# A change to a kernel

A Trainium2 kernel in Tile for eight cores. Each change is traced through the code before it is run; then its result is given, and at the end why.

## The reference

~~~python
import numpy as np
import jax
import jax.numpy as jnp
def _softmax(x, axis=-1):
    return jax.nn.softmax(x, axis=axis)
def _gelu(x):
    return jax.nn.gelu(x, approximate=True)
def _silu(x):
    return jax.nn.silu(x)
def _sigmoid(x):
    return jax.nn.sigmoid(x)
def _layernorm(x, axis=-1, eps=1e-05):
    m = jnp.mean(x, axis=axis, keepdims=True)
    v = jnp.var(x, axis=axis, keepdims=True)
    return (x - m) / jnp.sqrt(v + eps)
def _scatter_add(tgt, idx, src, axis=0):
    return tgt.at[idx].add(src)
def _segment_sum(src, seg, n):
    return jax.ops.segment_sum(src, seg, n)
kernel_name = 'mk_vit_tower_d1_tok_img2048_r4_a6f3b7'
def setup_float32(seed: int=0):
    np.random.seed(seed)
    _w = jnp.asarray
    def _rec_inputs():
        import jax
        import jax.numpy as jnp
        _rk = jax.random.key(0)
        x = -0.00286756 + 0.998052 * jax.random.normal(jax.random.fold_in(_rk, 1), (16, 192, 64, 2), jnp.float32)
        return x
    x = _rec_inputs()
    def _L0_tok_setup():
        import jax, jax.numpy as jnp
        import numpy as np
        H = 192
        N = 64
        CH = 1
        NSSM = 192
        L_VAL = 512
        key = jax.random.key(0)
        k_dt, k_C = jax.random.split(key, 2)
        log_dt = np.log(0.001) + jax.random.uniform(k_dt, (H,), dtype=jnp.float32) * (np.log(0.1) - np.log(0.001))
        B_ri = jnp.concatenate([jnp.ones((NSSM, N, 1), jnp.float32), jnp.zeros((NSSM, N, 1), jnp.float32)], axis=-1)
        inv_A_real = jnp.full((NSSM, N), np.log(0.5), dtype=jnp.float32)
        A_imag = jnp.tile(np.pi * jnp.arange(N, dtype=jnp.float32)[None, :], (NSSM, 1))
        C_ri = jax.random.normal(k_C, (CH, H, N, 2), dtype=jnp.float32)
        return {'log_dt': log_dt, 'B_ri': B_ri, 'inv_A_real': inv_A_real, 'A_imag': A_imag, 'C_ri': C_ri, 'L': L_VAL}
    _L0_tok_all = _L0_tok_setup()
    _L0_tok_in = {k: v for k, v in _L0_tok_all.items() if k in ('log_dt', 'B_ri', 'inv_A_real', 'A_imag')}
    del _L0_tok_all
    def _L0_attn_setup():
        import jax, jax.numpy as jnp
        import numpy as np
        B, S, HID = (1, 1024, 512)
        NH, NKV, D = (16, 4, 128)
        QPG = NH // NKV
        GROUP = (QPG + 2) * D
        TOTAL = NKV * GROUP
        key = jax.random.key(0)
        k0, k1, k2 = jax.random.split(key, 3)
        x = jax.random.normal(k0, (B, S, HID), dtype=jnp.float32)
        weight_qkv = jax.random.normal(k1, (TOTAL, HID), dtype=jnp.float32) * 0.02
        weight_proj = jax.random.normal(k2, (HID, NH * D), dtype=jnp.float32) * 0.02
        return {'x': x, 'weight_qkv': weight_qkv, 'weight_proj': weight_proj}
    _L0_attn_all = _L0_attn_setup()
    _L0_attn_in = {k: v for k, v in _L0_attn_all.items() if k in ('weight_qkv', 'weight_proj')}
    del _L0_attn_all
    def _L0_ffn_setup():
        import jax, jax.numpy as jnp
        import numpy as np
        TOP_K = 8
        key = jax.random.key(0)
        k1, k2, k3 = jax.random.split(key, 3)
        B, S, H, E = (4, 1024, 512, 64)
        hidden_states = jax.random.normal(k1, (B, S, H), dtype=jnp.float32)
        router_weight = jax.random.normal(k2, (E, H), dtype=jnp.float32)
        router_bias = jnp.zeros((E,), dtype=jnp.float32)
        expert_bias = jax.random.normal(k3, (E, H), dtype=jnp.float32) * 0.1
        return {'hidden_states': hidden_states, 'router_weight': router_weight, 'router_bias': router_bias, 'expert_bias': expert_bias}
    _L0_ffn_all = _L0_ffn_setup()
    _L0_ffn_in = {k: v for k, v in _L0_ffn_all.items() if k in ('router_weight', 'router_bias', 'expert_bias')}
    del _L0_ffn_all
    return {'x': x, 'L0_tok_log_dt': _L0_tok_in['log_dt'], 'L0_tok_B_ri': _L0_tok_in['B_ri'], 'L0_tok_inv_A_real': _L0_tok_in['inv_A_real'], 'L0_tok_A_imag': _L0_tok_in['A_imag'], 'L0_attn_weight_qkv': _L0_attn_in['weight_qkv'], 'L0_attn_weight_proj': _L0_attn_in['weight_proj'], 'L0_ffn_router_weight': _L0_ffn_in['router_weight'], 'L0_ffn_router_bias': _L0_ffn_in['router_bias'], 'L0_ffn_expert_bias': _L0_ffn_in['expert_bias']}
def reference_float32(x, L0_tok_log_dt, L0_tok_B_ri, L0_tok_inv_A_real, L0_tok_A_imag, L0_attn_weight_qkv, L0_attn_weight_proj, L0_ffn_router_weight, L0_ffn_router_bias, L0_ffn_expert_bias):
    import jax
    import jax.numpy as jnp
    def _L0_tok_ref(log_dt, B_ri, inv_A_real, A_imag, C_ri, L):
        import jax, jax.numpy as jnp
        import numpy as np
        H = 192
        N = 64
        CH = 1
        NSSM = 192
        L_VAL = 512
        dt = jnp.exp(log_dt)
        A = -jnp.exp(inv_A_real) + 1j * A_imag
        rep = H // A.shape[0]
        A = jnp.tile(A, (rep, 1))
        B = B_ri[..., 0] + 1j * B_ri[..., 1]
        B = jnp.tile(B, (rep, 1))[None]
        C = C_ri[..., 0] + 1j * C_ri[..., 1]
        C = (B[:, None, :, :] * C).reshape(-1, H, N)
        dtA = A * dt[:, None]
        C = C * (jnp.exp(dtA) - 1.0) / A
        ell = jnp.arange(L, dtype=jnp.float32)
        V = jnp.exp(dtA[:, :, None] * ell)
        K = 2.0 * jnp.einsum('chn,hnl->chl', C, V).real
        return K.astype(jnp.float32)
    def _L0_attn_ref(x, weight_qkv, weight_proj):
        import jax, jax.numpy as jnp
        import numpy as np
        B, S, HID = (1, 1024, 512)
        NH, NKV, D = (16, 4, 128)
        QPG = NH // NKV
        GROUP = (QPG + 2) * D
        TOTAL = NKV * GROUP
        b, s, _ = x.shape
        qkv = jnp.einsum('bsh,ph->bsp', x, weight_qkv).reshape(b, s, NKV, GROUP)
        q = qkv[..., :QPG * D].reshape(b, s, NKV, QPG, D)
        k = qkv[..., QPG * D:(QPG + 1) * D]
        v = qkv[..., (QPG + 1) * D:]
        scale = 1.0 / jnp.sqrt(jnp.float32(D))
        scores = jnp.einsum('bsgqd,btgd->bgqst', q, k) * scale
        causal = jnp.tril(jnp.ones((s, s), dtype=bool))
        scores = jnp.where(causal, scores, jnp.finfo(scores.dtype).min)
        attn = jax.nn.softmax(scores, axis=-1)
        out = jnp.einsum('bgqst,btgd->bsgqd', attn, v)
        out = out.reshape(b, s, NH * D)
        return jnp.einsum('bse,he->bsh', out, weight_proj)
    def _L0_ffn_ref(hidden_states, router_weight, router_bias, expert_bias):
        import jax, jax.numpy as jnp
        import numpy as np
        TOP_K = 8
        B, S, H = hidden_states.shape
        flat = hidden_states.reshape(B * S, H)
        logits = jnp.einsum('th,eh->te', flat, router_weight) + router_bias
        scores = jax.nn.softmax(logits, axis=-1)
        topk_w, topk_idx = jax.lax.top_k(scores, TOP_K)
        gathered_bias = expert_bias[topk_idx]
        out = flat * jnp.sum(topk_w, axis=-1, keepdims=True) + jnp.einsum('tk,tkh->th', topk_w, gathered_bias)
        return out.reshape(B, S, H)
    h = _L0_tok_ref(L0_tok_log_dt, L0_tok_B_ri, L0_tok_inv_A_real, L0_tok_A_imag, x, 512)
    h = h + _L0_attn_ref(_layernorm(h, axis=-1), L0_attn_weight_qkv, L0_attn_weight_proj)
    h = h + _L0_ffn_ref(_layernorm(h, axis=-1), L0_ffn_router_weight, L0_ffn_router_bias, L0_ffn_expert_bias)
    return h
_drawn_inputs = setup_float32
def setup_float32(seed=0):
    import zlib
    import numpy as np
    out = dict(_drawn_inputs(seed))
    spreads = {'L0_tok_inv_A_real': (-0.6931471824645996, 0.2), 'L0_ffn_router_bias': (0.0, 2.0)}
    factors = {}
    for name, (base, spread) in spreads.items():
        noise = np.random.default_rng([zlib.crc32(name.encode()), seed]).standard_normal(out[name].shape)
        drawn = base * np.exp(spread * noise) if base else spread * noise
        out[name] = jnp.asarray(drawn.astype(out[name].dtype))
    for name, factor in factors.items():
        out[name] = (out[name] * factor).astype(out[name].dtype)
    return out
def setup_inputs():
    return {k: jnp.asarray(v).astype(jnp.bfloat16) for k, v in setup_float32(0).items()}
def reference(**inputs):
    out = reference_float32(**{k: v.astype(jnp.float32) for k, v in inputs.items()})
    return jax.tree.map(lambda v: v.astype(jnp.bfloat16), out)
~~~

## The kernel

This version passes the check below. Parts that the changes do not touch are left out, as marked.

~~~python
import math
from contextlib import ExitStack
import ml_dtypes
import numpy as np
from concourse import mybir
from concourse.kernels.custom_comms.mesh import tile_mesh_alltoall_device, tile_mesh_allgather_device
F32 = mybir.dt.float32
I32 = mybir.dt.int32
I16 = mybir.dt.int16
BF16 = mybir.dt.bfloat16
ACT = mybir.ActivationFunctionType
ALU = mybir.AluOpType
AX = mybir.AxisListType
NCORE = 8
B, H, N, L = 16, 192, 64, 512
HL = H // NCORE
CB = B // NCORE
TOK = CB * H
NA = L // 128
NH, NKV, D = 16, 4, 128
E_ = 64
GROUPS = [list(range(8))]
TWO_PI = 2.0 * math.pi
SIN_SCALE = TWO_PI * (1.0 - 1e-6) / 65536.0
NEG = -1.0e30
EPS = 1e-5
def input_shard_spec():
    ax = ("core_a", "core_b", "hbm")
    return {
        "x": (None, ax, None, None),
        "L0_tok_log_dt": (ax,),
        "L0_tok_B_ri": (ax, None, None),
        "L0_tok_inv_A_real": (ax, None),
        "L0_tok_A_imag": (ax, None),
        "L0_attn_weight_qkv": (ax, None),
        "L0_attn_weight_proj": (None, ax),
    }
NW = HL * 128
NG = 2 * HL * NA
B1, B0 = 8, 16
HM = 16
NM = HM * (B1 + B0)
ND = (HL - HM) * 128
KF, KR = 100, 56
MAGIC = 12582912.0
MAGIC_TURN = MAGIC * 65536.0
def _tables():
    bf = ml_dtypes.bfloat16
    df = np.zeros((KF, NW + NG), np.float32)
    dr = np.zeros((KR, NM + NG + ND), np.float32)
    for h in range(HL):
        for piece in range(3):
            row = 32 * piece + h
            df[row, NG + h * 128 : NG + (h + 1) * 128] = np.arange(128) - 64
            for g in range(2):
                o = g * HL * NA + h * NA
                df[row, o : o + NA] = 128.0 * np.arange(NA) + 64
        for piece in range(2):
            row = 32 * piece + h
            if h < HM:
                dr[row, h * B1 : (h + 1) * B1] = B0 * np.arange(B1)
                o = HM * B1 + h * B0
                dr[row, o : o + B0] = np.arange(B0)
            else:
                o = NM + NG + (h - HM) * 128
                dr[row, o : o + 128] = np.arange(128)
            for g in range(2):
                o = g * HL * NA + h * NA
                dr[row, NM + o : NM + o + NA] = 128.0 * np.arange(NA)
    df[96, NG:] = 1.0
    df[97, : HL * NA] = 1.0
    df[98, HL * NA : NG] = 1.0
    df[99, NG:] = 1.0
    off = np.zeros((128, 128), np.float32)
    q = 16384.0
    off[96, 0::2] = q
    off[97, 0::2], off[97, 1::2] = q, -q
    off[98, :] = 2 * q
    off[99] = MAGIC
    swap = np.zeros((128, 128), np.float32)
    swap[np.arange(128), np.arange(128) ^ 1] = 1.0
    ident = np.eye(128, dtype=np.float32)
    i = np.arange(128)
    mask0 = np.where(i[None, :] <= i[:, None], 0.0, NEG)
    mask1 = np.where(np.arange(64)[None, :] <= (i % 64)[:, None], 0.0, NEG)
    consts = np.concatenate([ident, off, swap, mask0, mask1], axis=1)
    return df.astype(bf), dr.astype(bf), consts.astype(bf)
def kernel(tc, ins, outs):
    nc = tc.nc
    out = outs[0]
    df_np, dr_np, consts_np = _tables()
    df_d = nc.inline_tensor(df_np)
    dr_d = nc.inline_tensor(dr_np)
    consts_d = nc.inline_tensor(consts_np)
    x, log_dt, B_ri = ins["x"], ins["L0_tok_log_dt"], ins["L0_tok_B_ri"]
    invA, A_im = ins["L0_tok_inv_A_real"], ins["L0_tok_A_imag"]
    wqkv, wproj = ins["L0_attn_weight_qkv"], ins["L0_attn_weight_proj"]
    wr, rb, eb = ins["L0_ffn_router_weight"], ins["L0_ffn_router_bias"], ins["L0_ffn_expert_bias"]
    V, G, A, T = nc.vector, nc.gpsimd, nc.scalar, nc.tensor
    with ExitStack() as st:
        const = st.enter_context(tc.tile_pool(name="const", bufs=1))
        big = st.enter_context(tc.tile_pool(name="big", bufs=1))
        psum = st.enter_context(tc.psum_pool(name="psum", bufs=1))
# ... lines 104 to 110 stand in the diff
        bri = ssm.tile([HL, N, 2], BF16, name="bri")
        cst = const.tile([128, 576], BF16, name="cst")
        df = ssm.tile([KF, NW + NG], BF16, name="df")
        dr = ssm.tile([KR, NM + NG + ND], BF16, name="dr")
        xin = ssm.tile([128, 3, N * 2], BF16, name="xin")
        wq_nat = ssm.tile([128, 3, 512], BF16, name="wq_nat")
        wp_nat = const.tile([128, 4, 256], BF16, name="wp_nat")
        wr_nat = const.tile([E_, 512], BF16, name="wr_nat")
        rb_t = const.tile([1, E_], BF16, name="rb_t")
        eb_t = const.tile([E_ + 1, 512], BF16, name="eb_t")
        nc.sync.dma_start(out=inv_b[:], in_=invA[:, :])
        A.dma_start(out=ldt_b[:], in_=log_dt[:].unsqueeze(1))
        nc.sync.dma_start(out=aim_b[:], in_=A_im[:, :])
        A.dma_start(out=cst[:, 0:256], in_=consts_d[:, 0:256])
        nc.sync.dma_start(out=dr[:], in_=dr_d[:, :])
        A.dma_start(out=bri[:], in_=B_ri[:, :, :])
        nc.sync.dma_start(out=df[:, 0:1216], in_=df_d[:, 0:1216])
        nc.sync.dma_start(out=wq_nat[:], in_=wqkv[:, :].rearrange("(j p) f -> p j f", p=128))
        nc.sync.dma_start(
            out=xin[:],
            in_=x[:, :, :, :].rearrange("c h n r -> (c h) (n r)").rearrange("(j p) f -> p j f", p=128),
        )
        nc.sync.dma_start(out=df[:, 1216:], in_=df_d[:, 1216:])
        nc.sync.dma_start(out=cst[:, 256:], in_=consts_d[:, 256:])
        nc.sync.dma_start(out=wp_nat[:], in_=wproj[:, :].rearrange("(m p) e -> p m e", p=128))
        nc.sync.dma_start(out=wr_nat[:], in_=wr[:, :])
        nc.sync.dma_start(out=rb_t[:], in_=rb[:].unsqueeze(0))
        nc.sync.dma_start(out=eb_t[0:E_], in_=eb[:, :])
        ident = cst[:, 0:128]
        swap = cst[:, 256:384]
        mask0 = cst[:, 384:512]
        mask1 = cst[:, 512:576]
        epst = const.tile([128, 1], F32, name="epst")
        G.memset(epst[:], EPS)
        lr = ssm.tile([KR, 128], BF16, name="lr")
        G.memset(lr[:], 0.0)
        onesd = const.tile([128, 128], BF16, name="onesd")
        G.memset(onesd[:], 1.0 / L)
        ones = const.tile([1, 128], BF16, name="ones")
        G.memset(ones[:], 1.0)
        order = tc.manual_schedule(
            engines={mybir.EngineType.PE, mybir.EngineType.DVE, mybir.EngineType.Activation, mybir.EngineType.Pool}
        )
        order.__enter__()
        warm = ssm.tile([1, 1], F32, name="warm")
        A.activation(warm[:], epst[0:1], ACT.Exp)
        P2 = [HL, N, 2]
        def flat(t):
            return t.rearrange("h n r -> h (n r)")
        def two(ap):
            return ap.unsqueeze(2).broadcast_to(P2)
        dt = ssm.tile([HL, 1], F32, name="dt")
        A.activation(dt[:], ldt_b[:], ACT.Exp)
        eA = ssm.tile(P2, F32, name="eA")
        A.activation(eA[:], two(inv_b[:]), ACT.Exp)
        par = ssm.tile([HL, 5, N, 2], BF16, name="par")
        V.tensor_copy(par[:, 0], ldt_b[:].unsqueeze(2).broadcast_to(P2))
        V.tensor_copy(par[:, 1], two(inv_b[:]))
        V.tensor_copy(par[:, 2, :, 0], aim_b[:])
        V.tensor_scalar(par[:, 2, :, 1], aim_b[:], -1.0, None, op0=ALU.mult)
        lf = ssm.tile([128, 128], BF16, name="lf")
        V.tensor_copy(lf[:], cst[:, 128:256])
        f, fr, re = (ssm.tile(P2, F32, name=n) for n in ("f", "fr", "re"))
        V.tensor_scalar(re[:], eA[:], dt[:], -1.0, op0=ALU.mult, op1=ALU.mult)
        V.tensor_scalar(f[:], two(aim_b[:]), dt[:], 65536.0 / TWO_PI, op0=ALU.mult, op1=ALU.mult)
        rrem = ssm.tile(P2, F32, name="rrem")
        G.tensor_copy(lr[0:HL], flat(re[:]))
        G.tensor_tensor(flat(rrem[:]), flat(re[:]), lr[0:HL], op=ALU.subtract)
        G.tensor_copy(lr[32 : 32 + HL], flat(rrem[:]))
        G.tensor_copy(par[:, 3], two(bri[:, :, 0]))
        G.tensor_copy(par[:, 4, :, 0], bri[:, :, 1])
        G.tensor_scalar(par[:, 4, :, 1], bri[:, :, 1], -1.0, 1.0, op0=ALU.mult, op1=ALU.mult)
        V.tensor_scalar(fr[:], f[:], MAGIC_TURN, MAGIC_TURN, op0=ALU.add, op1=ALU.subtract)
        V.tensor_tensor(fr[:], f[:], fr[:], op=ALU.subtract)
        rem = fr
        for piece in range(3):
            view = lf[32 * piece : 32 * piece + HL, :]
            V.tensor_copy(view, flat(rem[:]))
            if piece < 2:
                nxt = ssm.tile(P2, F32, name=f"rem{piece}")
                V.tensor_tensor(flat(nxt[:]), flat(rem[:]), view, op=ALU.subtract)
                rem = nxt
        prT = ps([128, 5, HL], BF16, "o", "prT")
        for j in range(5):
            T.transpose(prT[:, j], flat(par[:, j]), ident[:HL, :HL])
# ... lines 196 to 198 left out
        A.activation(dtT[:], prT[:, 0], ACT.Exp)
        A.activation(eAT[:], prT[:, 1], ACT.Exp)
# ... lines 201 to 204 left out
        V.tensor_tensor(reT[:], eAT[:], dtT[:], op=ALU.mult)
        V.scalar_tensor_tensor(yi[:, 0], aimT, 65536.0 / TWO_PI, dtT[:], op0=ALU.mult, op1=ALU.mult)
        V.scalar_tensor_tensor(yi[:, 1], aimT, 32768.0 / TWO_PI, dtT[:], op0=ALU.mult, op1=ALU.mult)
        th = small("th")
        A.activation(th[:], reT[:], ACT.Tanh, scale=-0.5)
        den, a2 = small("den"), small("a2")
        G.tensor_tensor(den[:], eAT[:], eAT[:], op=ALU.mult)
        G.tensor_tensor(a2[:], aimT, aimT, op=ALU.mult)
        G.tensor_tensor(den[:], den[:], a2[:], op=ALU.add)
# ... lines 214 to 217 left out
        for o, n, dst in (
# ... lines 219 to 222 left out
        ):
            pr = ps([128, 512], F32, "q", "pr")
            T.matmul(pr[:, :n], lr[:], dr[:, o : o + n], start=True, stop=True)
            A.activation(dst, pr[:, :n], ACT.Exp)
        m1 = mm[:, 0 : HM * B1].rearrange("p (h b) -> p h b", h=HM)
        m0 = mm[:, HM * B1 :].rearrange("p (h b) -> p h b", h=HM)
        for i in range(4):
            hs = slice(4 * i, 4 * i + 4)
            G.tensor_tensor(
# ... lines 232 to 234 left out
                op=ALU.mult,
# ... lines 236 to 240 left out
        def phase(o, n):
            pf = ps([128, 512], F32, "s", "pf")
            T.matmul(pf[:, :n], lf[0:KF, :], df[:, o : o + n], start=True, stop=True)
            return pf
        def sine(i):
            pf = phase(NG + i * 512, 512)
            A.activation(sn[:, i * 512 : (i + 1) * 512], low16(pf[:]), ACT.Sin, scale=SIN_SCALE)
        def weight(eng, i):
            s = slice(i * 512, (i + 1) * 512)
            eng.tensor_tensor(wst[:, s], magf[:, s], sn[:, s], op=ALU.mult)
# ... lines 251 to 253 left out
        A.preload_act_table(ACT.Sin)
        syh = small("syh", 2)
        A.activation(
# ... lines 257 to 262 left out
        A.activation(gsin[:], low16(ti[:]), ACT.Sin, scale=SIN_SCALE)
        sine(0)
        wq_mine = ssm.tile([128, NA, 384], BF16, name="wq_mine")
        for half in range(2):
            tp = ps([128, 2, 512], BF16, "t", "tp")
            for k in range(2):
                for j in range(3):
                    a = half * 2 + k
                    T.transpose(tp[:, k, j * 128 : (j + 1) * 128], wq_nat[:, j, a * 128 : (a + 1) * 128], ident)
            V.tensor_copy(wq_mine[:, half * 2 : half * 2 + 2], tp[:, :, 0:384])
        wqT = big.tile([128, NCORE, NA, 384], BF16, name="wqT")
        tile_mesh_allgather_device(
            tc,
            wqT[:].rearrange("p r a e -> p r (a e)"),
# ... lines 277 to 282 left out
        ct = ps([128, 3, 128], BF16, "o", "ct")
        for j in range(3):
            T.transpose(ct[:, j, :], xin[:, j], ident)
        A.copy(cT[0][:].rearrange("p c h -> p (c h)"), ct[:].rearrange("p j q -> p (j q)"))
        weight(G, 0)
        weight(G, 1)
        ct1 = ps([128, B, HL], F32, "o", "ct1")
        T.matmul(ct1[:], swap, cT[0][:], start=True, stop=True)
        for i in range(2, 6):
            sine(i)
            if i == 3:
                A.copy(cT[1][:], ct1[:])
        A.preload_act_table_set("natural_log_exp_and_others")
        p, s2, t0 = small("p"), small("s2"), small("t0")
        sy, sh = syh[:, 0], syh[:, 1]
        V.tensor_scalar(p[:], th[:], 1.0, None, op0=ALU.add)
        V.scalar_tensor_tensor(den[:], th[:], 1.0, den[:], op0=ALU.subtract, op1=ALU.mult)
        V.reciprocal(den[:], den[:])
# ... lines 301 to 303 left out
        ma, mb, pp, bb, qq = small("ma", 2), small("mb", 2), small("pp", 2), small("bb", 2), small("qq", 2)
        V.scalar_tensor_tensor(bb[:], bT, 2.0, b2(den[:]), op0=ALU.mult, op1=ALU.mult)
        V.scalar_tensor_tensor(s2[:], sh, 2.0, sh, op0=ALU.mult, op1=ALU.mult)
        V.tensor_tensor(e1[:, 1], p[:], sy, op=ALU.mult)
        V.tensor_tensor(t0[:], s2[:], p[:], op=ALU.mult)
        gs = ssm.tile([128, 2, HL, NA], F32, name="gs")
        V.tensor_tensor(gs[:].rearrange("p g h a -> p (g h a)"), gmag[:], gsin[:], op=ALU.mult)
        V.scalar_tensor_tensor(e1[:, 0], th[:], 2.0, t0[:], op0=ALU.mult, op1=ALU.subtract)
        V.tensor_tensor(ma[:], e1[:], b2(eAT[:]), op=ALU.mult)
        V.tensor_tensor(mb[:], e1[:], b2(aimT), op=ALU.mult)
        V.tensor_tensor(pp[:, 0], ma[:, 0], mb[:, 1], op=ALU.subtract)
        V.tensor_tensor(pp[:, 1], mb[:, 0], ma[:, 1], op=ALU.add)
        V.tensor_tensor(ma[:], pp[:], b2(bb[:, 0]), op=ALU.mult)
        V.tensor_tensor(mb[:], pp[:], b2(bb[:, 1]), op=ALU.mult)
        V.tensor_tensor(qq[:, 0], ma[:, 0], mb[:, 1], op=ALU.subtract)
        V.tensor_tensor(qq[:, 1], mb[:, 0], ma[:, 1], op=ALU.add)
        xr = ssm.tile([128, 2, HL, NA], F32, name="xr")
        xi = ssm.tile([128, 2, HL, NA], F32, name="xi")
        g12 = ssm.tile([128, 2, HL, NA], F32, name="g12")
        for dst, k in ((xr, 0), (xi, 1)):
            V.tensor_tensor(
                dst[:],
                gs[:],
                qq[:, k].unsqueeze(1).unsqueeze(3).broadcast_to([128, 2, HL, NA]),
                op=ALU.mult,
            )
        V.tensor_tensor(g12[:, 0], xr[:, 0], xi[:, 1], op=ALU.add)
        V.tensor_tensor(g12[:, 1], xr[:, 1], xi[:, 0], op=ALU.subtract)
        u = ssm.tile([128, 2, HL, NA, B], BF16, name="u")
        def outer(eng, hg, r):
            hs = slice(hg * 8, hg * 8 + 8)
            cv = cT[r][:, :, hs].rearrange("p c h -> p h c").unsqueeze(2).broadcast_to([128, 8, NA, B])
            gv = g12[:, r, hs].unsqueeze(3).broadcast_to([128, 8, NA, B])
            eng.tensor_tensor(u[:, r, hs], cv, gv, op=ALU.mult)
        snd_h = big.tile([128, B, NA, HL], BF16, name="snd_h")
        snd_x = big.tile([128, B, NA, HL], BF16, name="snd_x")
        sq = ssm.tile([128, 3, B, NA, 8], BF16, name="sq")
        def ssm_heads(hg):
            kp = ps([128, 8, NA, B], F32, "o", "kp")
            for h8 in range(8):
                h = hg * 8 + h8
                for r in range(2):
                    T.matmul(
                        kp[:, h8].rearrange("p a c -> p (a c)"),
                        wst[:, h * 128 : (h + 1) * 128],
                        u[:, r, h].rearrange("p a c -> p (a c)"),
                        start=r == 0,
                        stop=r == 1,
                    )
            hv = snd_h[:, :, :, hg * 8 : hg * 8 + 8]
            A.copy(hv.rearrange("p c a h -> p a c h"), kp[:].rearrange("p h a c -> p a c h"))
            if hg < 2:
                A.activation(sq[:, hg].rearrange("p c a h -> p a c h"), kp[:].rearrange("p h a c -> p a c h"), ACT.Square)
            else:
                V.tensor_tensor(sq[:, hg], hv, hv, op=ALU.mult)
            return hv
        def norm_stats(hg, hv):
            stt = ps([128, 2, B, 8], F32, "q", "stt")
            for k, src in enumerate((hv, sq[:, hg])):
                for a in range(NA):
                    T.matmul(stt[:, k], onesd[:], src[:, :, a], start=a == 0, stop=a == NA - 1)
            m2, mub, var, rstd = (
                ssm.tile([128, B, 8], d, tag=n, bufs=2, name=n) for n, d in (("m2", F32), ("mub", BF16), ("var", F32), ("rstd", BF16))
            )
            A.activation(m2[:], stt[:, 0], ACT.Square)
            V.tensor_copy(mub[:], stt[:, 0])
            V.tensor_tensor(var[:], stt[:, 1], m2[:], op=ALU.subtract)
            A.activation(var[:], var[:], ACT.Ln, bias=epst[:])
            A.activation(rstd[:], var[:], ACT.Exp, scale=-0.5)
            xv = snd_x[:, :, :, hg * 8 : hg * 8 + 8]
            V.tensor_tensor(xv, hv, mub[:].unsqueeze(2).broadcast_to([128, B, NA, 8]), op=ALU.subtract)
            return xv, rstd
        def normalise(xv, rstd):
            V.tensor_tensor(xv, xv, rstd[:].unsqueeze(2).broadcast_to([128, B, NA, 8]), op=ALU.mult)
        outer(V, 0, 0)
        outer(G, 0, 1)
        outer(G, 2, 0)
        weight(V, 2)
        outer(V, 1, 0)
        outer(V, 1, 1)
        weight(V, 3)
        h0 = ssm_heads(0)
        outer(V, 2, 1)
        weight(V, 4)
        weight(V, 5)
        h1 = ssm_heads(1)
        n0 = norm_stats(0, h0)
        normalise(*n0)
        h2 = ssm_heads(2)
        n1 = norm_stats(1, h1)
        normalise(*n1)
        n2 = norm_stats(2, h2)
        normalise(*n2)
        G.memset(eb_t[E_ : E_ + 1], 1.0)
        pb, p1s = [[], []], []
        for i in range(2):
            for c in range(CB):
                t = const.tile([128, 4, 64], BF16, name=f"pb{c}{i}")
                G.memset(t[:], 0.0)
                pb[c].append(t)
        for g in range(NKV):
            t = const.tile([128, 2, CB, 192], BF16, name=f"p1_{g}")
            G.memset(t[:, :, 1, 0:64], 0.0)
            p1s.append(t)
        rx = big.tile([128, NCORE, CB, NA, HL], BF16, name="rx")
        rh = big.tile([128, NCORE, CB, NA, HL], BF16, name="rh")
        for src, dst in ((snd_x, rx), (snd_h, rh)):
            tile_mesh_alltoall_device(
                tc,
                dst[:].rearrange("p s c a h -> p s (c a h)"),
                src[:].rearrange("p (s c) a h -> p s (c a h)", c=CB),
                replica_groups=GROUPS,
            )
        wp_mine = big.tile([128, 2, 576], BF16, name="wp_mine")
        tp = ps([128, 2, 512], BF16, "t", "tp2")
        for k in range(2):
            for m in range(4):
                T.transpose(tp[:, k, m * 128 : (m + 1) * 128], wp_nat[:, m, k * 128 : (k + 1) * 128], ident)
        V.tensor_copy(wp_mine[:, :, 0:512], tp[:])
        wsum = const.tile([E_, 1], F32, name="wsum")
        V.tensor_reduce(wsum[:], wr_nat[:], axis=AX.X, op=ALU.add)
        wrc = const.tile([E_, 512], BF16, name="wrc")
        V.tensor_scalar(wsum[:], wsum[:], -1.0 / L, None, op0=ALU.mult)
        V.tensor_scalar(wrc[:], wr_nat[:], wsum[:], None, op0=ALU.add)
        wrT = const.tile([128, NA, E_], BF16, name="wrT")
        tp = ps([128, NA, E_], BF16, "t", "tp3")
        for a in range(NA):
            T.transpose(tp[:, a, :], wrc[:, a * 128 : (a + 1) * 128], ident[:E_, :E_])
        V.tensor_copy(wrT[:], tp[:])
        rp = ps([128, 2, E_], F32, "o", "rp")
        for k in range(2):
            for m in range(4):
                T.matmul(rp[:, k], wp_nat[:, m, k * 128 : (k + 1) * 128], wrT[:, m], start=m == 0, stop=m == 3)
        A.copy(wp_mine[:, :, 512:576], rp[:])
        rbp = ps([128, E_], F32, "o", "rbp")
        T.matmul(rbp[:], ones[:], rb_t[:], start=True, stop=True)
        rbb = const.tile([128, E_], F32, name="rbb")
        A.copy(rbb[:], rbp[:])
        wpT = big.tile([128, NCORE, 2, 576], BF16, name="wpT")
        tile_mesh_allgather_device(
            tc,
            wpT[:].rearrange("p r k e -> p r (k e)"),
            wp_mine[:].rearrange("p k e -> p (k e)"),
# ... lines 447 to 458 stand in the diff
                else:
                    G.tensor_copy(
                        dst[:, :, o : o + n].rearrange("p a (r h) -> p a r h", h=HL),
                        src[:, r : r + n // HL, c].rearrange("p r a h -> p a r h"),
                    )
        scale = 1.0 / math.sqrt(D)
        oT = big.tile([128, NH, TOK], BF16, name="oT")
        vs = []
        def project_v():
            for t in range(3):
                vp = ps([128, NKV, D], F32, "q", "vp")
                for a in range(NA):
                    T.matmul(vp[:], xT[:, a, t * 128 : (t + 1) * 128], wqT[:, 1::2, a, 256:384], start=a == 0, stop=a == NA - 1)
# ... lines 472 to 504 stand in the diff
            T.matmul(s0[:], ident, mask0.unsqueeze(1).broadcast_to([128, 4, 128]), start=True, stop=False)
            for i in range(4):
                T.matmul(s0[:, i], q0[:, i, c], kc[:, ko : ko + 128], start=False, stop=i == 3)
            s1_ = ps([128, 2, 192], F32, "s", "s1_")
            T.matmul(
                s1_[:, :, mo : mo + 64], ident, mask1.unsqueeze(1).broadcast_to([128, 2, 64]),
                start=True, stop=False, skip_group_check=True,
            )
            for i in range(2):
                T.matmul(
                    s1_[:, i], q1[:, c, 2 * i : 2 * i + 2].rearrange("p i s -> p (i s)"), kc,
                    start=False, stop=i == 1, skip_group_check=True,
                )
# ... lines 518 to 541 stand in the diff
            ko = 0 if c == 0 else 256
            for i in range(2):
                T.transpose(pt[:, 512 + i * 128 : 640 + i * 128], p1f[:, i, ko : ko + 128], ident)
            for i in range(2):
                T.transpose(pt[:, 768 + i * 128 : 896 + i * 128], p1f[:, i, 128:256], ident)
# ... lines 547 to 585 stand in the diff
            A.activation(e[:], lo[:], ACT.Exp, bias=nmx[:], accum_out=z[:])
# ... lines 587 to 592 stand in the diff
            V.scalar_tensor_tensor(wf[:], mr[:], -2.9e38, e[:], op0=ALU.is_lt, op1=ALU.mult)
            V.tensor_scalar(wt[:, 0:E_], wf[:], rz[:], None, op0=ALU.mult)
            V.scalar_tensor_tensor(rsS[:], sk[:], rz[:], rs[:], op0=ALU.mult, op1=ALU.mult)
# ... lines 596 to 601 stand in the diff
            pe = ps([128, 512], F32, "o", "pe")
# ... lines 603 to 608 stand in the diff
            tile_mesh_allgather_device(tc, every, mine[:], "R p f -> S p R f", replica_groups=GROUPS)
            ov = out[:, :, :].rearrange("(r c) h l -> c h r l", c=CB)
            if t == 0:
                nc.sync.dma_start(out=ov[0, 0:128], in_=every)
            elif t == 2:
                nc.sync.dma_start(out=ov[1, 0:128], in_=every)
# ... lines 615 to 642 stand in the diff
~~~

## The check

Each version is built for the chip and then run in the instruction-level simulator with its race detector on. The run must end, and the outputs must be finite and agree with the reference within bounds. A version can fail by a data race, a semaphore race, a deadlock, NaN or inf, wrong values, a read of memory that it has not written, or a refusal by the build. The simulator fills memory that was never written with NaN and refuses most reads of bytes that still belong to an earlier tile. Tile gives a tile its slot at its first write; tiles of one tag take their slots in the order in which the code first writes them, while other ready work may be reordered; a deadlock over slots is found when the kernel is built.

## Change 1, to the kernel above

~~~diff
--- before.py
+++ after.py
@@ -104,7 +104,7 @@
         ssm_cm = tc.tile_pool(name="ssm", bufs=1)
         ssm = ssm_cm.__enter__()
         def ps(shape, dt, tag, name):
-            return psum.tile(shape, dt, tag=tag, bufs=2, name=name)
+            return psum.tile(shape, dt, tag=tag, bufs={"q": 3, "s": 2, "t": 1, "o": 2}[tag], name=name)
         aim_b = ssm.tile([HL, N], BF16, name="aim_b")
         inv_b = ssm.tile([HL, N], BF16, name="inv_b")
         ldt_b = ssm.tile([HL, 1], BF16, name="ldt_b")
@@ -447,12 +447,11 @@
             "R p f -> S p R f",
             replica_groups=GROUPS,
         )
-        order.__exit__(None, None, None)
         ssm_cm.__exit__(None, None, None)
         sb = st.enter_context(tc.tile_pool(name="sb", bufs=2, reuse_waits="tile"))
         xT = big.tile([128, NA, TOK], BF16, name="xT")
         hT = big.tile([128, NA, TOK], BF16, name="hT")
-        for dst, src in ((xT, rx), (hT, rh)):
+        def by_token(dst, src):
             for o, n, c, r, h in ((0, 192, 0, 0, 0), (256, 120, 1, 0, 0), (376, 8, 1, 5, 0), (192, 16, 1, 5, 8), (208, 48, 1, 6, 0)):
                 if n < HL:
                     G.tensor_copy(dst[:, :, o : o + n], src[:, r, c, :, h : h + n])
@@ -472,33 +471,34 @@
                 vt = const.tile([128, NKV, D], BF16, name=f"v{t}")
                 A.copy(vt[:], vp[:])
                 vs.append(vt)
-        def project_qk(g):
+        qkv = []
+        for g in range(NKV):
             q0 = const.tile([128, 4, CB, 128], BF16, name=f"q0_{g}")
             q1 = const.tile([128, CB, 4, 64], BF16, name=f"q1_{g}")
             kt = const.tile([128, TOK], BF16, name=f"kt_{g}")
-            def proj(i):
-                blk = g * 6 + i
-                pp = ps([128, TOK], F32, "q", "qkp")
-                for a in range(NA):
-                    T.matmul(
-                        pp[:].rearrange("p (c r h) -> p c r h", c=CB, r=NCORE),
-                        wqT[:, blk // 3, a, (blk % 3) * 128 : (blk % 3 + 1) * 128],
-                        rx[:, :, :, a].rearrange("p r c h -> p c r h"),
-                        start=a == 0,
-                        stop=a == NA - 1,
-                    )
-                v = pp[:].rearrange("p (c s) -> p c s", c=CB)
-                return v[:, :, 0:128], v[:, :, 128:192]
-            lo, hi = proj(4)
-            A.copy(kt[:].rearrange("p (k s) -> p k s", k=3)[:, 0:3:2], lo)
-            A.copy(kt[:, 128:256].rearrange("p (c s) -> p c s", c=CB), hi)
-            for i in range(4):
-                lo, hi = proj(i)
+            qkv.append((q0, q1, kt))
+        def project(g, i):
+            q0, q1, kt = qkv[g]
+            blk = g * 6 + i
+            pp = ps([128, TOK], F32, "q", "qkp")
+            for a in range(NA):
+                T.matmul(
+                    pp[:].rearrange("p (c r h) -> p c r h", c=CB, r=NCORE),
+                    wqT[:, blk // 3, a, (blk % 3) * 128 : (blk % 3 + 1) * 128],
+                    rx[:, :, :, a].rearrange("p r c h -> p c r h"),
+                    start=a == 0,
+                    stop=a == NA - 1,
+                )
+            v = pp[:].rearrange("p (c s) -> p c s", c=CB)
+            lo, hi = v[:, :, 0:128], v[:, :, 128:192]
+            if i == 4:
+                V.tensor_copy(kt[:].rearrange("p (k s) -> p k s", k=3)[:, 0:3:2], lo)
+                V.tensor_copy(kt[:, 128:256].rearrange("p (c s) -> p c s", c=CB), hi)
+            else:
                 V.tensor_scalar(q0[:, i], lo, scale, None, op0=ALU.mult)
                 A.mul(q1[:, :, i], hi, scale)
-            return q0, q1, kt
-        def softmax(g, c, qk, p1):
-            q0, q1, kt = qk
+        def scores(g, c):
+            q0, q1, kt = qkv[g]
             kc = kt[:, c * 192 : c * 192 + 192]
             ko, mo = (0, 128) if c == 0 else (64, 0)
             s0 = ps([128, 4, 128], F32, "s", "s0")
@@ -518,24 +518,32 @@
             nm = sb.tile([128, 6], F32, tag="nm", bufs=3, name="nm")
             V.tensor_reduce(nm[:, 0:4], s0[:], axis=AX.X, op=ALU.max, negate=True)
             V.tensor_reduce(nm[:, 4:6], s1_[:], axis=AX.X, op=ALU.max, negate=True)
+            return s0, s1_, nm
+        def exps(g, c, st):
+            s0, s1_, nm = st
+            p1 = p1s[g]
             ss = sb.tile([128, 6], F32, tag="ss", bufs=3, name="ss")
             p0 = sb.tile([128, 4, 128], BF16, tag="p0", bufs=3, name="p0")
             for i in range(4):
                 A.activation(p0[:, i], s0[:, i], ACT.Exp, bias=nm[:, i : i + 1], accum_out=ss[:, i : i + 1])
             for i in range(2):
                 A.activation(p1[:, i, c], s1_[:, i], ACT.Exp, bias=nm[:, 4 + i : 5 + i], accum_out=ss[:, 4 + i : 5 + i])
+            return p0, ss
+        def scaled(g, c, pst):
+            p0, ss = pst
+            p1 = p1s[g]
             rs = sb.tile([128, 6], F32, tag="rs6", bufs=3, name="rs6")
-            V.reciprocal(rs[:], ss[:])
+            V.reciprocal(rs[:, 0:4], ss[:, 0:4])
             for i in range(4):
                 if i < 2:
                     V.tensor_scalar(p0[:, i], p0[:, i], rs[:, i : i + 1], None, op0=ALU.mult)
                 else:
                     G.tensor_scalar(p0[:, i], p0[:, i], rs[:, i : i + 1], 1.0, op0=ALU.mult, op1=ALU.mult)
-            V.tensor_scalar(p1[:, 0, c], p1[:, 0, c], rs[:, 4:5], None, op0=ALU.mult)
-            G.tensor_scalar(p1[:, 1, c], p1[:, 1, c], rs[:, 5:6], 1.0, op0=ALU.mult, op1=ALU.mult)
-            return p0
-        def attend(g, c, p0):
-            pbg, p1f = pb[c][g % 2], p1s[g][:].rearrange("p i c t -> p i (c t)")
+            V.reciprocal(rs[:, 4:6], ss[:, 4:6])
+            for i in range(2):
+                V.tensor_scalar(p1[:, i, c], p1[:, i, c], rs[:, 4 + i : 5 + i], None, op0=ALU.mult)
+        def transposed(g, c, pst):
+            p0, p1f = pst[0], p1s[g][:].rearrange("p i c t -> p i (c t)")
             pt = ps([128, 1024], BF16, "t", "pt")
             for i in range(4):
                 T.transpose(pt[:, i * 128 : (i + 1) * 128], p0[:, i], ident)
@@ -547,39 +555,47 @@
             pts = sb.tile([128, 768], BF16, tag="pts", bufs=3, name="pts")
             V.tensor_copy(pts[:], pt[:, 0:768])
             rows = slice(64 * c, 64 * c + 64)
-            A.copy(pbg[rows], pt[rows, 768:1024].rearrange("p (i s) -> p i s", i=4))
+            A.copy(pb[c][g % 2][rows], pt[rows, 768:1024].rearrange("p (i s) -> p i s", i=4))
+            return pts
+        def values(g, c, pts):
             og = oT[:, 4 * g : 4 * g + 4]
             op = ps([128, 4, 128], F32, "o", "op")
             T.matmul(op[:].rearrange("p i s -> p (i s)"), vs[2 * c][:, g], pts[:, 0:512], start=True, stop=True)
-            (V.tensor_copy if c else A.copy)(og[:, :, 256 * c : 256 * c + 128], op[:])
+            A.copy(og[:, :, 256 * c : 256 * c + 128], op[:])
             op1 = ps([128, 4, 64], F32, "o", "op1")
-            T.matmul(op1[:], vs[1][:, g], pbg[:], start=True, stop=False)
+            T.matmul(op1[:], vs[1][:, g], pb[c][g % 2][:], start=True, stop=False)
             T.matmul(op1[:], vs[2 * c][:, g], pts[:, 512:768].rearrange("p (i s) -> p i s", i=4), start=False, stop=True)
             V.tensor_copy(og[:, :, 128 + 64 * c : 192 + 64 * c], op1[:])
         every_all = big.tile([128, 3, NCORE, 512], BF16, name="every_all")
+        lgs = []
         accs = {}
-        def proj(t, tag, heads):
+        def proj(t, heads, first=False):
             ts = slice(t * 128, (t + 1) * 128)
-            if t not in accs:
-                accs[t] = ps([128, 512], F32, tag, "acc"), ps([128, E_], F32, tag, "lg")
-                acc, lg = accs[t]
+            if first:
+                if not lgs:
+                    lgs.append(ps([128, 3, E_], F32, "q", "lg"))
+                accs[t] = ps([128, 512], F32, "q", "acc")
+            acc, lg = accs[t], lgs[0][:, t]
+            if first:
                 for a in range(NA):
-                    T.matmul(lg[:], hT[:, a, ts], wrT[:, a], start=a == 0, stop=False)
+                    T.matmul(lg, hT[:, a, ts], wrT[:, a], start=a == 0, stop=False, skip_group_check=True)
                     T.matmul(acc[:, a * 128 : (a + 1) * 128], hT[:, a, ts], ident, start=a == 0, stop=False)
-            acc, lg = accs[t]
             for k in heads:
                 T.matmul(acc[:], oT[:, k, ts], wpT[:, k // 2, k % 2, 0:512], start=False, stop=k == NH - 1)
-                T.matmul(lg[:], oT[:, k, ts], wpT[:, k // 2, k % 2, 512:576], start=False, stop=k == NH - 1)
+                T.matmul(
+                    lg, oT[:, k, ts], wpT[:, k // 2, k % 2, 512:576], start=False, stop=k == NH - 1, skip_group_check=True
+                )
         def ffn(t):
-            acc, lg = accs[t]
+            acc, lg = accs[t], lgs[0][:, t]
             w = lambda shape, name, dtp=F32: sb.tile(shape, dtp, tag=name, name=name)
             st6, mv, rs = w([128, 6], "st6"), w([128, 2], "mv"), w([128, 1], "rs")
             V.bn_stats(st6[:], acc[:])
             V.bn_aggr(mv[:], st6[:])
             A.activation(rs[:], mv[:, 1:2], ACT.Ln, bias=epst[:])
             A.activation(rs[:], rs[:], ACT.Exp, scale=-0.5)
+            yield
             lo, t8 = w([128, E_], "lo"), w([128, 8], "t8")
-            V.scalar_tensor_tensor(lo[:], lg[:], rs[:], rbb[:], op0=ALU.mult, op1=ALU.add)
+            V.scalar_tensor_tensor(lo[:], lg, rs[:], rbb[:], op0=ALU.mult, op1=ALU.add)
             V.max(t8[:], lo[:])
             nmx, e, z, e8, sk = w([128, 1], "nmx"), w([128, E_], "e"), w([128, 1], "z"), w([128, 8], "e8"), w([128, 1], "sk")
             V.tensor_scalar(nmx[:], t8[:, 0:1], -1.0, None, op0=ALU.mult)
@@ -587,6 +603,7 @@
             A.activation(e8[:], t8[:], ACT.Exp, bias=nmx[:], accum_out=sk[:])
             mr = w([128, E_], "mr")
             V.match_replace(mr[:], t8[:], lo[:], -3.0e38)
+            yield
             rz, rsS, al = w([128, 1], "rz"), w([128, 1], "rsS"), w([128, 1], "al")
             wf, wt = w([128, E_], "wf"), w([128, E_ + 1], "wt", BF16)
             V.reciprocal(rz[:], z[:])
@@ -596,6 +613,7 @@
             V.scalar_tensor_tensor(wt[:, E_ : E_ + 1], rsS[:], -1.0, mv[:, 0:1], op0=ALU.mult, op1=ALU.mult)
             wp_ = ps([E_ + 1, 128], BF16, "t", "wp_")
             T.transpose(wp_[:], wt[:], ident)
+            yield
             V.tensor_scalar(al[:], rsS[:], 1.0, None, op0=ALU.add)
             wT = w([E_ + 1, 128], "wT", BF16)
             V.tensor_copy(wT[:], wp_[:])
@@ -603,6 +621,7 @@
             T.matmul(pe[:], wT[:], eb_t[:], start=True, stop=True)
             base = w([128, 512], "base")
             A.activation(base[:], acc[:], ACT.Copy, scale=al[:])
+            yield
             mine = sb.tile([128, 512], BF16, tag="mine", bufs=3, name="mine")
             V.tensor_tensor(mine[:], pe[:], base[:], op=ALU.add)
             every = every_all[:, t]
@@ -615,28 +634,57 @@
             else:
                 nc.sync.dma_start(out=ov[0, 128:192], in_=every[0:64])
                 A.dma_start(out=ov[1, 128:192], in_=every[64:128])
-        qk = [project_qk(0)]
+        def drain(gen):
+            for _ in gen:
+                pass
+        by_token(xT, rx)
+        for i in (4, 0, 1, 2, 3):
+            project(0, i)
+        fill0 = None
         for g in range(NKV):
-            p0 = softmax(g, 0, qk[g], p1s[g])
-            if g == 0:
-                project_v()
+            st_ = scores(g, 0)
+            pst = exps(g, 0, st_)
             if g + 1 < NKV:
-                qk.append(project_qk(g + 1))
-            attend(g, 0, p0)
-        p0s = [softmax(0, 1, qk[0], p1s[0])]
-        proj(0, "q", range(0, 8))
-        p0s.append(softmax(1, 1, qk[1], p1s[1]))
-        attend(0, 1, p0s[0])
-        proj(0, "q", range(8, 16))
-        p0s.append(softmax(2, 1, qk[2], p1s[2]))
-        ffn(0)
-        attend(1, 1, p0s[1])
-        p0s.append(softmax(3, 1, qk[3], p1s[3]))
-        proj(1, "q", range(0, 8))
-        attend(2, 1, p0s[2])
-        proj(1, "q", range(8, 12))
-        attend(3, 1, p0s[3])
-        proj(1, "q", range(12, 16))
-        ffn(1)
-        proj(2, "s", range(0, 16))
-        ffn(2)
+                for i in (4, 0, 1):
+                    project(g + 1, i)
+                if g == 0:
+                    project_v()
+                    by_token(hT, rh)
+                scaled(g, 0, pst)
+                project(g + 1, 2)
+                pts = transposed(g, 0, pst)
+                project(g + 1, 3)
+                values(g, 0, pts)
+            else:
+                proj(0, range(0, 12), first=True)
+                scaled(g, 0, pst)
+                st_ = scores(0, 1)
+                pts = transposed(g, 0, pst)
+                pst = exps(0, 1, st_)
+                proj(1, (), first=True)
+                values(g, 0, pts)
+                proj(0, range(12, 16))
+        f0 = ffn(0)
+        next(f0)
+        for g in range(NKV):
+            scaled(g, 1, pst)
+            next(f0, None)
+            if g + 1 < NKV:
+                st_ = scores(g + 1, 1)
+            pts = transposed(g, 1, pst)
+            if g + 1 < NKV:
+                pst = exps(g + 1, 1, st_)
+            next(f0, None)
+            if g == 3:
+                drain(f0)
+                proj(2, (), first=True)
+            if g > 0:
+                proj(1, range(4 * g - 4, 4 * g))
+            values(g, 1, pts)
+        proj(1, range(12, 16))
+        f1 = ffn(1)
+        next(f1)
+        proj(2, range(0, 16))
+        drain(f1)
+        drain(ffn(2))
+        order.__exit__(None, None, None)
~~~

### Trace

1. The diff, hunk by hunk.
 - `ps`: PSUM slots become q 3, s 2, t 1, o 2, where every tag had 2. The total stays 8.
 - `order.__exit__` moves to the end, so PE, DVE, Activation and Pool keep code order through the attention and FFN phases. `by_token(dst, src)` replaces the xT/hT loop.
 - `project_qk` becomes the preallocated `qkv` and `project(g, i)`. The kt copies move to DVE.
 - `softmax` is split into `scores`, `exps` and `scaled`; `attend` into `transposed` and `values`.
 - `lg` goes from one bank per t to one tile `[128, 3, E_]`, tag q, shared by the three t. `acc` is always tag q. `skip_group_check=True` is added on the lg matmuls.
 - `ffn` becomes a generator with four yields.
 - The driver loop is rewritten, interleaving `proj(0)`, `proj(1)` and `proj(2)`.

2. PSUM size. 3+2+1+2 = 8 slots of one 2 KiB bank. The largest tiles are `[128, 512]` F32 = 2048 B, `pt` `[128, 1024]` BF16 = 2048 B and `tp` `[128, 2, 512]` BF16 = 2048 B. The new `lg` is 3*64*4 = 768 B. Eight banks fit.

3. Does tag t with one slot deadlock now that engines keep code order? A cycle needs a new tile's first write placed before the old tile's last read.
 - Early tiles: each `tp` is followed by its `V.tensor_copy` before the next one, and tp2 and tp3 behave alike.
 - In the last loop, `next(f0)` before the loop runs stage 1. At g=0 the first `next` runs stage 2, then `transposed(0,1)` writes and reads pt, then the second `next` runs stage 3 and writes `wp_`.
 - At g=1 the first `next` runs stage 4, with `V.tensor_copy(wT[:], wp_[:])`, before `transposed(1,1)` writes pt.
 - `ffn(1)` is drained with no pt in between. No cycle on t.

4. Tag s. `scores(g+1, 0)` comes after `exps(g, 0)`, which holds the last reads of s0 and s1_. `scores(0,1)` comes after `exps(3,0)`. `scores(g+1,1)` comes after `exps(g,1)`. At most two are live.

5. Tag o. `values` writes op, reads it, writes op1, reads it. `pe` is written in stage 4 at g=1 and read in stage 5 (`V.tensor_tensor(mine[:], pe[:], base[:]`) at the second `next` of g=1, before `values(1,1)`. No clash.

6. Tag q with three slots. During g=0..2 each qkp is read within its own `project`, and vp within `project_v`. At g=3 `lg` and acc0 take two slots and acc1 the third. acc2 is first written at g=3 of the second loop, after `drain(f0)`. The last acc0 read is `A.activation(base[:], acc[:], ACT.Copy, scale=al[:])` in stage 4, at g=1. So the slot is free and no deadlock follows.

7. SBUF and names. q0, q1 and kt have the same names, shapes and pool as before, and sb tags keep their bufs, so there is no visible growth. Does each moved read have its writer first?
 - xT is filled by `by_token(xT, rx)` before `project_v`; hT by `by_token(hT, rh)` at g=0, before `proj(0, ..., first=True)` at g=3.
 - `oT[:, 4g:4g+4, 0:128]` is written by `values(g,0)`. `proj(0, range(0,12))` at g=3 needs groups 0 to 2 in token columns 0:128; those copies are emitted at g=0..2. Heads 12..15 follow `values(3,0)`.
 - `proj(1)` reads columns 128:256, from op1 of c=0 (128:192) and c=1 (192:256). At g, `proj(1, range(4g-4, 4g))` follows `values(g-1,1)`. The order holds.
 - `transposed(g,0)` reads `p1f[:, i, 128:256]`, whose upper half is the zeroed c=1 block, and `exps(g,1)` comes later. The zeros are still there.

8. Operand legality. `V.tensor_copy(kt..., lo)` reads PSUM from DVE into SBUF bf16 with a single PSUM input, which is legal. Pool operations in `scaled` touch SBUF only. `V.scalar_tensor_tensor(lo[:], lg, rs[:], rbb[:], ...)` has one PSUM tensor and the rest in SBUF. All closed.

9. Are the three lg groups safe in one bank? Each opens with `T.matmul(lg, hT[:, a, ts], wrT[:, a], start=a == 0, stop=False, skip_group_check=True)`. The Trainium skill's PSUM page says that a matmul with first_mm clears the written bits of the whole 2 KiB bank over the quadrants it writes, not only its own columns, and that a later matmul without it overwrites wherever the bit is clear. All outputs here cover 128 partitions, so all four quadrants are cleared. The columns are t*64 to t*64+63 of one bank.

10. Is the clear really bank-wide for this code? `acc[:, a * 128 : (a + 1) * 128]` with `start=a == 0` needs it: a=1..3 write columns 128..511 of a slot recycled from qkp with start=False, which is right only if the a=0 start cleared those columns too. The code depends on the rule that endangers lg.

11. PE order by hand, kept by the manual schedule:
 - `proj(0, range(0, 12), first=True)`: lg[:,0] starts, takes four hT terms and heads 0..11. Its bits are set and stop has not been given.
 - `proj(1, (), first=True)`: lg[:,1] with a=0 has start=True. The bits of columns 0..63 are cleared, data kept; lg[:,1] then sums its four hT terms.
 - `proj(0, range(12, 16))`: head 12 writes lg[:,0] with start=False on clear bits, so it overwrites. Heads 13..15 add.
 lg[:,0] ends as heads 12..15 alone. The hT part and twelve heads are lost.

12. Does the same happen to t=1? Second loop: g=1 runs heads 0..3 and g=2 heads 4..7 of lg[:,1]. At g=3 `proj(2, (), first=True)` starts lg[:,2] and clears columns 64..127. Then `proj(1, range(8, 12))` overwrites at head 8. lg[:,1] keeps heads 8..15 only. lg[:,2] has no later start, so it is whole. The acc tiles sit in their own banks and are unharmed.

13. Does it reach the output? `lo = lg*rs + rbb` feeds `V.max`, the exponentials, `sk`, `wf` and `rsS`, so top-8 choice and weight sum change for 256 of 384 tokens per core. `al = rsS + 1` scales the whole normalised row and `wT` chooses expert biases. The router weights are unit normal over 512 features, so the lost terms are most of each logit. Values stay finite: lg holds real sums and the exponentials subtract the maximum.

14. Could a race be reported first? V's read of lg[:,0] in stage 2 lies between PE writes to lg[:,1] in the same bank. Tile serialises two engines on one bank of a tile, and the PE writes to lg[:,0] all precede that read in code order. `skip_group_check=True` on these matmuls keeps the group check from objecting.

15. Weighing. Slot order, readiness of inputs and legality close. One fault is certain on every schedule: the starts of lg[:,1] and lg[:,2] clear the written bits of groups still open in their shared bank. No error is raised for it, so the forecast is finite but wrong router logits for t=0 and t=1, and an output mismatch.

Verdict before the run: it gives wrong values (chance of passing: 4 in 100).

### Result

The version gave wrong values.

~~~text
AssertionError: relative error 8.895983e-02 > 2e-2
assert 0.08895982757428397 < 0.02
~~~

## Trying a fix

Steps 11 and 12 found it: the relative error 8.895983e-02, above 2e-2, comes from lg[:,0] and lg[:,1], whose open sums lose their written bits at a later start. The repair needs one start per lg bank; only t=0 may give it.

~~~diff
--- before.py
+++ after.py
@@ -579,5 +579,5 @@
             if first:
                 for a in range(NA):
-                    T.matmul(lg, hT[:, a, ts], wrT[:, a], start=a == 0, stop=False, skip_group_check=True)
+                    T.matmul(lg, hT[:, a, ts], wrT[:, a], start=a == 0 and t == 0, stop=False, skip_group_check=True)
                     T.matmul(acc[:, a * 128 : (a + 1) * 128], hT[:, a, ts], ident, start=a == 0, stop=False)
             for k in heads:
~~~

The manual order puts t=0 first on PE, so its start clears the whole bank. The first matmuls of t=1 and t=2 then find their disjoint 64 columns clear and overwrite, and later ones add, with no sum interrupted. Slots stay at 8 banks and no order changes. The remaining risks are the simulator's handling of a group without a start and an ordering or value fault that the mismatch hid; both look small. Chance of passing: 91 in 100.

The patched version passed the check.

The run confirms that the outputs come within bounds once the later groups open without a start; the patched version was not run on a chip. The patch cures the fault and gives up nothing: the shared tile and the interleaving stay. "The repair needs one start per lg bank; only t=0 may give it" is too narrow. An earlier matmul whose start clears the bank before all three groups would do as well, provided that it writes only zeros to their 192 columns or does not write them at all. On trn2 a VectorE memset of those columns to 0.0 before the groups, with no start on any of their matmuls, would do too. The printed lines show no other place to mend.

## Why change 1 failed

The Trainium skill's PSUM page gives the deciding rule: a first_mm matmul clears the written bits, not the data, of the whole 2 KiB bank over the quadrants it writes, and a later matmul without it overwrites where the bit is clear. Before the change each t had its own lg tile, hence a bank that no other open group shared. A trn2 chip would be harmed: the page reports this overwrite as measured, with no error raised.

The trace in hindsight. Steps 9 to 12 decided it: bank-wide clear, PE order, then the overwrites at head 12 for t=0 and head 8 for t=1. The recount agrees: 192 columns, 768 B, 256 of 384 tokens per core. One side remark in step 13 is false: `al` does not scale a normalised row. `A.activation(base[:], acc[:], ACT.Copy, scale=al[:])` scales the unnormalised sum in `acc`; the 1 in `al` keeps the residual and `rsS` carries the norm's factor, while the mean term enters through the last column of `wt`. Wrong logits still reach the output through `rsS`, so the forecast is not affected.

Step 6 holds: `lg`, acc0 and acc1 fill the three q slots, and acc2 takes the slot of acc0, whose last read comes at g=1, before acc2's first write at g=3.

The result settles step 13's question whether the damage reaches the output, and step 14's whether a race or a refusal comes first: neither did. Slots and input readiness in steps 3 to 7 are consistent with the patched version, which passed with the same order and tags.

To carry over. When accumulation groups that stay open across each other are packed into one PSUM bank, check every later start=True in that bank and those quadrants against the groups still unfinished, above all where `skip_group_check=True` is added.
